# A change to a kernel

A Trainium2 kernel in raw Bass. Each change is traced through the code before it is run; then its result is given, and at the end why.

## The reference

~~~python
import numpy as np
import jax
import jax.numpy as jnp
def _softmax(x, axis=-1):
    return jax.nn.softmax(x, axis=axis)
def _gelu(x):
    return jax.nn.gelu(x, approximate=True)
def _silu(x):
    return jax.nn.silu(x)
def _sigmoid(x):
    return jax.nn.sigmoid(x)
def _layernorm(x, axis=-1, eps=1e-5):
    m = jnp.mean(x, axis=axis, keepdims=True)
    v = jnp.var(x, axis=axis, keepdims=True)
    return (x - m) / jnp.sqrt(v + eps)
def _scatter_add(tgt, idx, src, axis=0):
    return tgt.at[idx].add(src)
def _segment_sum(src, seg, n):
    return jax.ops.segment_sum(src, seg, n)
kernel_name = 'mk_adj_resnorm_d1_adj_64_16c427'
def setup_inputs(seed: int = 0):
    np.random.seed(seed)
    _w = jnp.asarray
    def _rec_inputs():
        import jax
        import jax.numpy as jnp
        _gk = jax.random.key(seed)
        x = -9.806e-05 + 1 * jax.random.normal(jax.random.fold_in(_gk, 1), (8192, 64), jnp.float32)
        _a = jax.random.bernoulli(jax.random.fold_in(_gk, 2), 0.00195312, (8192, 8192))
        _a = jnp.logical_or(_a, jnp.swapaxes(_a, -1, -2))
        _a = jnp.logical_or(_a, jnp.eye(8192, dtype=bool))
        _af = _a.astype(jnp.float32)
        adj = _af
        return x, adj
    x, adj = _rec_inputs()
    def _L0_gnn_setup():
        import jax, jax.numpy as jnp
        import numpy as np
        N, D_IN, D_OUT = (8192, 64, 64)
        MAX_NEIGH = 100
        DECAY = 0.5
        key = jax.random.key(seed)
        k1, k2, k3, k4 = jax.random.split(key, 4)
        stdv = 1.0 / np.sqrt(D_OUT)
        inputs = {'input': jax.random.normal(k1, (N, D_IN), dtype=jnp.float32), 'adj': jax.random.randint(k2, (N, N), 0, 2).astype(jnp.float32), 'weight': jax.random.uniform(k3, (D_IN, D_OUT), minval=-stdv, maxval=stdv, dtype=jnp.float32), 'bias': jax.random.uniform(k4, (D_OUT,), minval=-stdv, maxval=stdv, dtype=jnp.float32)}
        return inputs
    _L0_gnn_all = _L0_gnn_setup()
    _L0_gnn_in = {k: v for k, v in _L0_gnn_all.items() if k in ('weight', 'bias', )}
    del _L0_gnn_all
    return {
        "x": x,
        "adj": adj,
        "L0_gnn_weight": _L0_gnn_in["weight"],
        "L0_gnn_bias": _L0_gnn_in["bias"],
    }
def reference(x, adj, L0_gnn_weight, L0_gnn_bias):
    import jax
    import jax.numpy as jnp
    def _L0_gnn_ref(input, adj, weight, bias):
        import jax, jax.numpy as jnp
        import numpy as np
        N, D_IN, D_OUT = (8192, 64, 64)
        MAX_NEIGH = 100
        DECAY = 0.5
        support = input @ weight
        mask = (adj != 0).astype(support.dtype)
        rank = jnp.cumsum(mask, axis=1)
        deg = rank[:, -1:]
        k = jnp.minimum(deg, float(MAX_NEIGH))
        pos = rank - (deg - k)
        w = mask * jnp.where(pos > 0, DECAY ** (k - pos), 0.0)
        out = w @ support + bias
        return out
    x = _layernorm(x + _L0_gnn_ref(x, adj, L0_gnn_weight, L0_gnn_bias), axis=-1)
    return x
_drawn_inputs = setup_inputs
def setup_inputs(seed=0):
    import zlib
    import numpy as np
    out = dict(_drawn_inputs(seed))
    spreads = {}
    factors = {}
    for name, (base, spread) in spreads.items():
        noise = np.random.default_rng([zlib.crc32(name.encode()), seed]).standard_normal(out[name].shape)
        drawn = base * np.exp(spread * noise) if base else spread * noise
        out[name] = jnp.asarray(drawn.astype(out[name].dtype))
    for name, factor in factors.items():
        out[name] = (out[name] * factor).astype(out[name].dtype)
    return out
~~~

## The kernel

This version passes the check below. Parts that the changes do not touch are left out, as marked.

~~~python
def bass_decayed_graph_layernorm(nc, x_columns, adj_blocks, weight, bias, out):
    from contextlib import ExitStack
    from concourse import mybir
    fp32, bf16, fp16 = mybir.dt.float32, mybir.dt.bfloat16, mybir.dt.float16
    u16, i32 = mybir.dt.uint16, mybir.dt.int32
    ALU = mybir.AluOpType
    ACT = mybir.ActivationFunctionType
    AX = mybir.AxisListType
    P = 128
    D, N = x_columns.shape
    GROUPS, BLOCKS, ROWS = adj_blocks.shape[1], adj_blocks.shape[3], adj_blocks.shape[4]
    CHAINS = 2
    CS = range(CHAINS)
    SLABS = N // (ROWS * CHAINS)
    PAIRS = N // P // 2
    STEPS = SLABS * PAIRS
    BANK = 512
    HALVES = ROWS // BANK
    TILES = ROWS // P
    HI, LO, OVER = 0, 1, 2
    UNITS = 4
    MASKS = 7
# ... lines 23 to 30 stand in the diff
    MAX_NEIGH = 100
    OWN = 128
    START = 255
    SPENT = START - MAX_NEIGH
    ABSENT = OWN + SPENT
    ONE = (134 << 7) - 128
    SMALL = 127 - MAX_NEIGH
    TOP = 14
    BIAS, MANTISSA = 127, 23
    EPS = 1e-5
    HALF = N // 2
# ... lines 42 to 49 stand in the diff
        def sb(name, shape, dt):
            return ctx.enter_context(nc.sbuf_tensor(name, shape, dt))
        def pb(name, shape, dt):
            return ctx.enter_context(nc.psum_tensor(name, shape, dt))
        def sem(name):
# ... lines 55 to 75 stand in the diff
        sup_left = sb("sup_left", [P, CHAINS, PARTS, D], fp16)
        left_unscaled = sb("left_unscaled", [P, D], fp32)
        count_hi = sb("count_hi", [P, P], bf16)
# ... lines 79 to 85 stand in the diff
        halves = [sb(f"halves{c}", [P, TILES, 6], fp32) for c in CS]
        moments = [sb(f"moments{c}", [P, TILES, 2], fp32) for c in CS]
# ... lines 88 to 112 stand in the diff
        bias_loaded = sem("bias_loaded")
        x_left_made = sem("x_left_made")
        sup_summed = sem("sup_summed")
        left_summed = sem("left_summed")
        step_kept = sem("step_kept")
        left_kept = sem("left_kept")
        scale_steps = sem("scale_steps")
        largest_found = sem("largest_found")
        turned_made = sem("turned_made")
        scales_spread = sem("scales_spread")
        scales_made = sem("scales_made")
# ... lines 124 to 135 stand in the diff
        left_weighed = sem("left_weighed")
        summed = [sem(f"summed{c}") for c in CS]
        sums_copied = [sem(f"sums_copied{c}") for c in CS]
        turns_made = [sem(f"turns_made{c}") for c in CS]
        norm_steps = [sem(f"norm_steps{c}") for c in CS]
        inverted = [sem(f"inverted{c}") for c in CS]
        stored = [sem(f"stored{c}") for c in CS]
        stored_last = [sem(f"stored_last{c}") for c in CS]
        def number(b, i):
            return 2 * i + (b == HI)
        rounds = []
        for i in range(STEPS):
            rounds += [(LO, i), (HI, i)]
            if i > 0 and i % PAIRS == 0:
                rounds.append((OVER, i // PAIRS - 1))
        rounds.append((OVER, SLABS - 1))
        def chains_of(b, i):
            return (1, 0) if b == LO and i > 1 and i % PAIRS == 1 else (0, 1)
        units = [(c, i, TWO) for i in range(0, STEPS - TWO, TWO) for c in CS]
        units += [(c, i, 1) for i in range(STEPS - TWO, STEPS) for c in CS]
        unit_of = {(c, i + k): (u, k) for u, (c, i, pairs) in enumerate(units) for k in range(pairs)}
        masks_made = [(i + k, c) for c, i, pairs in units for k in range(pairs)]
# ... lines 158 to 168 stand in the diff
        def _(sp):
            def load(u):
                c, i, pairs = units[u]
                if u >= UNITS:
                    c_before, i_before, pairs_before = units[u - UNITS]
                    sp.wait_ge(mask_ready[c_before], i_before + pairs_before)
                g, k = divmod(i, TWO)
# ... lines 176 to 198 stand in the diff
                  .then_inc(stored_last[c], 16)
            for c in CS:
                sp.wait_ge(stored[c], (SLABS - 1) * 16)
                sp.wait_ge(stored_last[c], 16)
        @block.gpsimd
        def _(pool):
            def step(made):
                made.then_inc(const_steps, 1)
            step(pool.memset(count_hi[:, :], 0.0))
            step(pool.memset(count_lo[:, :], 0.0))
# ... lines 209 to 234 stand in the diff
                               base=-D, pattern=[[-1, D]], channel_multiplier=1).then_inc(consts_made, 1)
            pool.memset(ones_f[:, :], 1.0).then_inc(consts_made, 1)
# ... lines 237 to 280 stand in the diff
                    .then_inc(inverted[c], 1)
            def store(slab, c):
# ... lines 283 to 301 stand in the diff
                    if slab > 0 and n == NORM_LAST[c]:
                        store(slab - 1, c)
            for c in CS:
# ... lines 305 to 315 stand in the diff
            act.wait_ge(left_summed, 1)
# ... lines 317 to 323 stand in the diff
                act.activation(wts_left[:, :].bitcast(u16), count[0][:, :], ACT.Relu,
                               bias=shift[:, 1:2], scale=float(OWN)).then_inc(left_weighed, 1)
# ... lines 326 to 335 stand in the diff
            for b, i in rounds:
                if b == OVER:
                    weigh_left(i)
                    continue
                for c in chains_of(b, i):
                    weigh(b, i, c)
                if i == 0 and b == HI:
                    act.wait_ge(scales_made, 1)
# ... lines 344 to 352 stand in the diff
            for c in CS:
                copy_sums(SLABS - 1, c)
        @block.vector
        def _(dve):
            def compare(i, c):
                j, (u, k) = i % MASKS, unit_of[c, i]
# ... lines 359 to 373 stand in the diff
                if i % PAIRS == 0:
                    dve.wait_ge(consts_made, CONSTS)
                    dve.tensor_scalar(of, of, start[WINDOW, 0:1], None, ALU.subtract).then_inc(carried[c], 1)
# ... lines 377 to 414 stand in the diff
            def take_scales():
                dve.wait_ge(scales_spread, 1)
# ... lines 417 to 442 stand in the diff
                for t in range(TILES):
                    now = dve.bn_stats(halves[c][:, t, :], y[c][:, t, :])
                now.then_inc(norm_steps[c], 1)
                dve.wait_ge(norm_steps[c], slab * NORM + STATS)
                for t in range(TILES):
                    now = dve.bn_aggr(moments[c][:, t, :], halves[c][:, t, :])
                now.then_inc(norm_steps[c], 1)
                dve.wait_ge(norm_steps[c], slab * NORM + MOMENTS)
                dve.tensor_scalar(var[c][:, :], moments[c][:, :, 1], EPS, None, ALU.add)\
                   .then_inc(norm_steps[c], 1)
            def norm_last(slab, c):
                dve.wait_ge(norm_steps[c], slab * NORM + VAR)
                dve.tensor_tensor(y[c][:, :, :], y[c][:, :, :],
                                  moments[c][:, :, 0:1].broadcast_to([P, TILES, D]), ALU.subtract)\
                   .then_inc(norm_steps[c], 1)
                dve.wait_ge(norm_steps[c], slab * NORM + CENTRED)
                dve.wait_ge(inverted[c], slab + 1)
# ... lines 460 to 486 stand in the diff
                lower_left(c)
            for i in range(STEPS):
                slab, n = divmod(i, PAIRS)
                wanted = compared_by(min(i + 1, STEPS - 1))
                for c in CS:
                    if i > 1:
# ... lines 493 to 507 stand in the diff
                        norm_first(slab - 1, c)
# ... lines 509 to 517 stand in the diff
                norm_first(SLABS - 1, c)
            for c in CS:
                norm_last(SLABS - 1, c)
        @block.tensor
        def _(pe):
            mm = nc.tensor.matmul
            def halves_of(t):
                return [t[:, h * BANK:(h + 1) * BANK] for h in range(HALVES)]
            def count_pair(b, i, c):
                m = mask[i % MASKS]
                counts = halves_of(count[c])
                if number(b, i) > 0:
                    pe.wait_ge(wts_ready[c], number(b, i))
                if b == LO:
                    if c == 0 and i > 1 and i % PAIRS == 1:
                        pe.wait_ge(left_weighed, i // PAIRS)
                    pe.wait_ge(mask_ready[c], i + 1)
                    for h in range(HALVES):
                        mm(counts[h], count_lo[:, :], m[:, LO, c, h * BANK:(h + 1) * BANK],
                           start=True, stop=False)
                    pe.wait_ge(carried[c], i + 1)
                for h in range(HALVES):
                    now = mm(counts[h], (count_all if b == LO else count_hi)[:, :],
                             m[:, HI, c, h * BANK:(h + 1) * BANK], start=b == HI, stop=True)
# ... lines 542 to 569 stand in the diff
                for h, sums_of in enumerate(halves_of(acc[c])):
# ... lines 571 to 582 stand in the diff
                if b == LO:
                    if n == 0:
                        return [(HI, i - 1)] if i > 0 else []
                    return [] if n == 1 else [(LO, i - 2), (HI, i - 2)] if n == 2 else [(HI, i - 1)]
# ... lines 587 to 607 stand in the diff
                    count_left_over(i)
                    continue
                for c in chains_of(b, i):
                    count_pair(b, i, c)
# ... lines 612 to 631 stand in the diff
    import concourse.bacc as bacc
    import numpy as np
    from concourse import mybir
    from concourse.bass_utils import run_bass_kernel_spmd
    P, GROUP, ROWS = 128, 4, 1024
    x, adj = np.asarray(inputs["x"]), np.asarray(inputs["adj"])
    n = x.shape[0]
    adj_blocks = adj.T.reshape(n // (P * GROUP), GROUP, P, n // ROWS, ROWS)[::-1, ::-1].transpose(3, 0, 2, 1, 4)
    laid_out = {
        "x_columns": x.T,
        "adj_blocks": adj_blocks,
        "weight": np.asarray(inputs["L0_gnn_weight"]),
        "bias": np.asarray(inputs["L0_gnn_bias"]),
# ... lines 645 to 651 left out
    out_shape = (n // ROWS, P, ROWS // P, x.shape[1])
# ... lines 653 to 656 left out
~~~

## The check

Each version is built for the chip and then run in the instruction-level simulator with its race detector on. The run must end, and the outputs must be finite and agree with the reference within bounds. A version can fail by a data race, a semaphore race, a deadlock, NaN or inf, wrong values, a read of memory that it has not written, or a refusal by the build. The simulator fills memory that was never written with NaN and refuses most reads of bytes that still belong to an earlier tile.

## Change 1, to the kernel above

~~~diff
--- before.py
+++ after.py
@@ -23,8 +23,7 @@
     AHEAD = [4, 3, 2, 1]
     TWO = 2
     WINDOW = slice(96, 128)
-    X_LOAD, X_MASK = 20, 28
-    WTS = 6
+    WTS = 3
     TAKE, NORM_FIRST, NORM_LAST = 2, (4, 6), (6, 8)
     PARTS = 2
     assert PARTS * D == P
@@ -42,8 +41,9 @@
     PREP = BANK // D
     PREPS = N // P // PREP
     KEPT = 5
-    CONSTS = 11
-    LEFT = 2 * PAIRS
+    CONSTS = 14
+    LEFT = 2 * PAIRS * CHAINS
+    assert LEFT == P
     ADDED, TURNED, STATS, MOMENTS, VAR, CENTRED, SCALED = range(1, 8)
     NORM = SCALED
     with ExitStack() as ctx:
@@ -55,21 +55,23 @@
             return ctx.enter_context(nc.semaphore(name))
         adj_ring = [sb(f"adj_ring{r}", [P, BLOCKS, ROWS], fp32) for r in range(UNITS)]
         mask = [sb(f"mask{i}", [P, 2, CHAINS, ROWS], bf16) for i in range(MASKS)]
-        left = sb("left", [P, ROWS], bf16)
-        rows = [sb(f"rows{i}", [P, ROWS], bf16) for i in range(2)]
-        wts = [[sb(f"wts{c}_{i}", [P, ROWS], bf16) for i in range(WTS)] for c in CS]
+        mask_rows = [sb(f"mask_rows{i}", [P, ROWS], bf16) for i in range(2)]
+        left_before = [sb(f"left_before{i}", [P, ROWS], bf16) for i in range(2)]
+        wts = [sb(f"wts{i}", [P, 2, CHAINS, ROWS], bf16) for i in range(WTS)]
         wts_left = sb("wts_left", [P, ROWS], bf16)
         x_cols = sb("x_cols", [P, HALF], fp32)
-        x_left = sb("x_left", [P, CHAINS, LEFT], fp32)
-        w_sb = sb("w_sb", [P, D], fp32)
-        largest = sb("largest", [P, PREPS + 1], fp32)
+        x_left = sb("x_left", [P, 2, PAIRS, 2, CHAINS], fp32)
+        w_both = sb("w_both", [P, 2, D], fp32)
+        largest = sb("largest", [P, PREPS], fp32)
         largest_row = sb("largest_row", [P, 1], fp32)
         exponent = sb("exponent", [1, 4], fp32)
-        scales = sb("scales", [P, 3], fp32)
+        scales = sb("scales", [P, 2 + CHAINS], fp32)
         ident = sb("ident", [P, P], fp32)
         both_parts = sb("both_parts", [P, D], fp32)
+        of_half = sb("of_half", [P, CHAINS, D], fp32)
         ones_f = sb("ones_f", [1, P], fp32)
         but_last = sb("but_last", [1, P], fp32)
+        of_chain = sb("of_chain", [1, CHAINS, P], fp32)
         shift = sb("shift", [P, 2], fp32)
         start = sb("start", [P, 1], fp32)
         support = sb("support", [P, PAIRS, 2, PARTS, D], fp16)
@@ -79,7 +81,8 @@
         count_lo = sb("count_lo", [P, P], bf16)
         count_all = sb("count_all", [P, P], bf16)
         count_left = sb("count_left", [P, P], bf16)
-        count_rows = sb("count_rows", [P, P], bf16)
+        count_before = sb("count_before", [P, P], bf16)
+        count_last = [sb(f"count_last{c}", [P, P], bf16) for c in CS]
         bias_sb = sb("bias_sb", [P, 1], fp32)
         sums = [sb(f"sums{c}", [P, ROWS], fp32) for c in CS]
         y = [sb(f"y{c}", [P, TILES, D], fp32) for c in CS]
@@ -88,25 +91,28 @@
         var = [sb(f"var{c}", [P, TILES], fp32) for c in CS]
         inv = [sb(f"inv{c}", [P, TILES], fp32) for c in CS]
         minus_half = sb("minus_half", [P, TILES], fp32)
-        left_adj = sums[1]
         count = [pb(f"count{c}", [P, ROWS], fp32) for c in CS]
         acc = [pb(f"acc{c}", [P, ROWS], fp32) for c in CS]
         prep_bank = [t[:, h * BANK:(h + 1) * BANK] for t in count + acc for h in range(HALVES)]
         kept = [t[:, h * BANK:(h + 1) * BANK] for t in sums for h in range(HALVES)]
         kept.append(y[0][:, :, :].rearrange("p t d -> p (t d)"))
-        left_bank, turned, spread_scales = acc[0][:, 0:D], acc[0][0:1, P:2 * P], acc[0][:, 2 * P:2 * P + 3]
-        prep_steps = [(quarter, b) for first in (0, 1) for b in (LO, HI) for quarter in (first, first + 2)]
+        left_bank, turned = acc[0][:, 0:D], acc[0][0:1, P:2 * P]
+        spread_scales = acc[0][:, 2 * P:2 * P + 2 + CHAINS]
+        prep_steps = [(b, n) for n in range(0, PAIRS // 2, 4) for b in (LO, HI)]
         def of_step(s, part):
-            quarter, b = prep_steps[s]
-            return support[:, quarter * PREP:(quarter + 1) * PREP, b, part, :]
+            b, n = prep_steps[s]
+            return support[:, :, b, part, :].rearrange("p (q n) d -> p q n d", q=2)[:, :, n:n + 4, :]
         def unscaled(s):
-            return (kept[s] if s < KEPT else prep_bank[s]).rearrange("p (t d) -> p t d", d=D)
-        all_scale, up_scale, down_scale = scales[:, 0:1], scales[:, 2:3], scales[:, 1:2]
-        def left_rows(c):
-            return slice(c * LEFT, (c + 1) * LEFT)
+            return (kept[s] if s < KEPT else prep_bank[s]).rearrange("p (n q d) -> p q n d", q=2, d=D)
+        down_scale, up_scale = scales[:, 0:1], scales[:, 1:2]
+        def turned_to(slab, c):
+            return acc[c][:, 0:BANK] if slab < SLABS - 1 else count[1][:, c * BANK:(c + 1) * BANK]
+        def left_scale(c):
+            return scales[:, 2 + c:3 + c]
         const_steps = sem("const_steps")
         consts_made = sem("consts_made")
         tables_made = sem("tables_made")
+        w_cleared = sem("w_cleared")
         rows_cleared = sem("rows_cleared")
         w_loaded = sem("w_loaded")
         cols_loaded = sem("cols_loaded")
@@ -124,12 +130,10 @@
         sup_upper = sem("sup_upper")
         sup_lower = sem("sup_lower")
         adj_loaded = [sem(f"adj_loaded{r}") for r in range(UNITS)]
-        left_loaded = sem("left_loaded")
         mask_ready = [sem(f"mask_ready{c}") for c in CS]
-        left_ready = sem("left_ready")
         carried = [sem(f"carried{c}") for c in CS]
-        last_kept = sem("last_kept")
-        row_saved = [sem(f"row_saved{i}") for i in range(MASKS)]
+        mask_rows_saved = [sem(f"mask_rows_saved{i}") for i in range(MASKS)]
+        left_before_saved = [sem(f"left_before_saved{i}") for i in range(WTS)]
         counted = [sem(f"counted{c}") for c in CS]
         wts_ready = [sem(f"wts_ready{c}") for c in CS]
         left_counted = sem("left_counted")
@@ -158,11 +162,8 @@
         def compared_by(i):
             j = min(STEPS, i + AHEAD[min(i // PAIRS, SLABS - 1)]) - 1
             return max(masks_made.index((j, c)) for c in CS) + 1
-        def x_of(slab, c):
-            part, column = divmod((c * SLABS + slab) * ROWS, HALF)
-            return slice(part * D, (part + 1) * D), column
-        def bias_rows(c):
-            return slice((1 - c) * D, (2 - c) * D)
+        def uses(k, i, ring, saved=False):
+            return len([j for j in range(k, i, ring) if not (saved and j % PAIRS == PAIRS - 1)])
         of_groups = adj_blocks.rearrange("s g p b r -> (s g) p b r")
         block = ctx.enter_context(nc.Block())
         @block.sync
@@ -176,23 +177,9 @@
                 sp.dma_start(adj_ring[u % UNITS][:, 0:2 * pairs, :],
                              of_groups[c * SLABS * GROUPS + g, :, 2 * k:2 * (k + pairs), :])\
                   .then_inc(adj_loaded[u % UNITS], 16)
-            def load_left(slab):
-                if slab > 0:
-                    sp.wait_ge(turns_made[1], slab)
-                else:
-                    sp.wait_ge(sup_lower, PREPS)
-                for c in CS:
-                    for k in range(2):
-                        for b, p in ((HI, P - 1), (LO, 0)):
-                            sp.dma_start(left_adj[4 * c + 2 * k + b::8, :],
-                                         adj_blocks[c * SLABS + slab, :, p, 2 * k + b, :])\
-                              .then_inc(left_loaded, 16)
-            sp.dma_start(x_cols[:, :], x_columns.rearrange("d (h n) -> h d n", n=HALF))\
-              .then_inc(cols_loaded, 16)
+            sp.dma_start(x_cols[:, :], x_columns.rearrange("d (h n) -> (d h) n", h=2)).then_inc(cols_loaded, 16)
             for u in range(len(units)):
                 load(u)
-                if u % PAIRS == X_LOAD:
-                    load_left(u // PAIRS)
             for c in CS:
                 sp.wait_ge(norm_steps[c], SLABS * NORM)
                 sp.dma_start(out[c * SLABS + SLABS - 1, :, :, :], y[c][:, :, :])\
@@ -209,26 +196,30 @@
             step(pool.memset(count_all[:, :], -1.0))
             step(pool.memset(ident[:, :], 0.0))
             step(pool.memset(both_parts[:, :], 0.0))
+            step(pool.memset(of_half[:, :, :], 0.0))
             step(pool.memset(but_last[:, :], 1.0))
+            step(pool.memset(of_chain[:, :, :], 0.0))
             step(pool.memset(shift[:, :], -float(OWN * ABSENT)))
             step(pool.memset(start[:, :], 0.0))
-            step(pool.memset(x_left[:, :, :], 0.0))
-            pool.wait_ge(const_steps, 9)
-            for t, later in ((count_hi, 0), (count_lo, 1)):
+            step(pool.memset(x_left[:, :, :, :, :], 0.0))
+            pool.wait_ge(const_steps, 11)
+            for t in (count_hi, count_lo):
                 step(pool.affine_select(out=t[:, :], in_=t[:, :], compare_op=ALU.is_ge, fill=-1.0,
-                                        base=later, pattern=[[1, P]], channel_multiplier=-1))
+                                        base=0, pattern=[[1, P]], channel_multiplier=-1))
             step(pool.affine_select(out=both_parts[:, :], in_=both_parts[:, :], compare_op=ALU.not_equal, fill=1.0,
                                     base=0, pattern=[[-1, D]], channel_multiplier=1))
-            pool.wait_ge(const_steps, 12)
-            for t, later in ((count_hi, 0), (count_lo, 1)):
+            pool.wait_ge(const_steps, 14)
+            for t in (count_hi, count_lo):
                 step(pool.affine_select(out=t[:, :], in_=t[:, :], compare_op=ALU.not_equal,
-                                        fill=float(OWN), base=-later, pattern=[[-1, P]],
-                                        channel_multiplier=1))
-            pool.wait_ge(const_steps, 14)
-            pool.memset(count_hi[:, P - 1:P], 0.0).then_inc(consts_made, 1)
-            pool.memset(count_lo[:, P - 1:P], -1.0 / OWN).then_inc(consts_made, 1)
-            pool.memset(count_all[:, P - 1:P], -1.0 / OWN).then_inc(consts_made, 1)
+                                        fill=float(OWN), base=0, pattern=[[-1, P]], channel_multiplier=1))
+            pool.wait_ge(const_steps, 16)
+            for t in (count_hi, count_lo, count_all):
+                pool.memset(t[:, P - 1:P], -1.0 / OWN).then_inc(consts_made, 1)
             pool.memset(but_last[0:1, P - 1:P], 0.0).then_inc(consts_made, 1)
+            for c in CS:
+                pool.memset(of_chain[0:1, c, c::CHAINS], 1.0).then_inc(consts_made, 1)
+                pool.affine_select(out=of_half[:, c, :], in_=of_half[:, c, :], compare_op=ALU.not_equal, fill=1.0,
+                                   base=-c, pattern=[[-2, D]], channel_multiplier=1).then_inc(consts_made, 1)
             pool.affine_select(out=ident[:, :], in_=ident[:, :], compare_op=ALU.not_equal, fill=1.0,
                                base=0, pattern=[[-1, P]], channel_multiplier=1).then_inc(consts_made, 1)
             pool.affine_select(out=both_parts[:, :], in_=both_parts[:, :], compare_op=ALU.not_equal, fill=1.0,
@@ -237,44 +228,34 @@
             pool.memset(minus_half[:, :], -0.5).then_inc(consts_made, 1)
             pool.affine_select(out=shift[:, 0:1], in_=shift[:, 0:1], compare_op=ALU.not_equal, fill=float(ONE),
                                base=1 - P, pattern=[[0, 1]], channel_multiplier=1).then_inc(consts_made, 1)
+            for c in CS:
+                step(pool.affine_select(out=shift[:, 1:2], in_=shift[:, 1:2], compare_op=ALU.not_equal,
+                                        fill=float(OWN * ((OWN + 1) * START - ABSENT)),
+                                        base=-(4 * (PAIRS - 1) + c), pattern=[[0, 1]], channel_multiplier=1))
+                pool.wait_ge(const_steps, 17 + c)
             pool.affine_select(out=start[:, :], in_=start[:, :], compare_op=ALU.not_equal, fill=float(START),
                                base=1 - P, pattern=[[0, 1]], channel_multiplier=1).then_inc(consts_made, 1)
-            pool.memset(sup_left[:, :, :, :], 0.0).then_inc(consts_made, 1)
-            for t in rows:
-                pool.memset(t[:, :], 0.0).then_inc(rows_cleared, 1)
             pool.wait_ge(consts_made, CONSTS)
             pool.wait_ge(cols_loaded, 16)
-            for c in CS:
-                for h in range(2):
-                    if c + h > 0:
-                        pool.wait_ge(x_left_made, 2 * c + h)
-                    pool.tensor_copy(x_left[h * D:(h + 1) * D, c, h * PAIRS:(h + 1) * PAIRS]
-                                     .rearrange("d (k a) -> d k a", a=2),
-                                     x_cols[h * D:(h + 1) * D, :]
-                                     .rearrange("d (k a) -> d k a", a=2 * P)[:, :, ::2 * P - 1])\
-                        .then_inc(x_left_made, 1)
-            pool.wait_ge(x_left_made, 4)
-            step(pool.memset(count_left[:, :], 0.0))
-            step(pool.memset(count_rows[:, :], 0.0))
-            steps = 16
-            pool.wait_ge(const_steps, steps)
+            for h in range(2):
+                for b in (HI, LO):
+                    column = (1 - b) * P + P - 1
+                    pool.tensor_copy(x_left[:, h, h * PAIRS // 2:(h + 1) * PAIRS // 2, b, :],
+                                     x_cols[:, column::2 * P].rearrange("p (k c) -> p k c", c=1)
+                                     .broadcast_to([P, PAIRS // 2, CHAINS])).then_inc(x_left_made, 1)
+            for t in [count_left, count_before] + count_last:
+                step(pool.memset(t[:, :], 0.0))
+            pool.wait_ge(const_steps, 22)
             def fill(at, value, base, pattern):
-                step(pool.affine_select(out=at, in_=at, compare_op=ALU.not_equal, fill=value,
-                                        base=base, pattern=pattern, channel_multiplier=1))
-            for c in CS:
-                own = count_left[:, left_rows(c)].rearrange("p (k a) -> p k a", a=4)
-                by_pair = count_rows[:, left_rows(c)].rearrange("p (k a) -> p k a", a=2)
-                for at, value, base, pattern in (
-                        (own, OWN + 1.0, 5 - P - 4 * c, [[8, GROUPS], [1, 4]]),
-                        (own[:, 1:GROUPS, 0], 1.0, 8 - P - 4 * c, [[8, GROUPS - 1]]),
-                        (own[:, :, 2], 1.0, 6 - P - 4 * c, [[8, GROUPS]]),
-                        (by_pair[:, :, 1], -1.0, 2 - LEFT - c, [[2, PAIRS]]),
-                        (by_pair[:, 1:PAIRS, 0], -1.0, 2 - LEFT - c, [[2, PAIRS - 1]]),
-                        (by_pair[:, 0:1, 0], 1.0, -(95 + 32 * c), [[0, 1]])):
-                    fill(at, value, base, pattern)
-                    steps += 1
-                    pool.wait_ge(const_steps, steps)
-            pool.memset(minus_half[:, :], -0.5).then_inc(tables_made, 1)
+                return pool.affine_select(out=at, in_=at, compare_op=ALU.not_equal, fill=value,
+                                          base=base, pattern=pattern, channel_multiplier=1)
+            of_pair = count_before.rearrange("p (k b c) -> p k b c", b=2, c=CHAINS)
+            step(fill(of_pair[:, 0:PAIRS - 1, HI, :], OWN + 1.0, -4 - 2 * LO, [[-4, PAIRS - 1], [-1, CHAINS]]))
+            pool.wait_ge(const_steps, 23)
+            fill(of_pair[:, 1:PAIRS, LO, :], 1.0, -4, [[-4, PAIRS - 1], [-1, CHAINS]]).then_inc(tables_made, 1)
+            fill(count_left[:, :], float(OWN), 0, [[-1, P]]).then_inc(tables_made, 1)
+            for c in CS:
+                fill(count_last[c][:, 2 * LO + c:2 * LO + c + 1], 1.0, 1 - P, [[0, 1]]).then_inc(tables_made, 1)
             def invert(slab, c):
                 pool.wait_ge(norm_steps[c], slab * NORM + VAR)
                 pool.tensor_tensor(inv[c][:, :], var[c][:, :], minus_half[:, :], ALU.pow)\
@@ -283,19 +264,28 @@
                 pool.wait_ge(norm_steps[c], slab * NORM + SCALED)
                 pool.dma_start(out[c * SLABS + slab, :, :, :], y[c][:, :, :])\
                     .then_inc(stored[c], 16)
-            def save_row(i):
+            def at_pair(t, n):
+                k = PAIRS - 1 - n
+                return t[4 * k:4 * k + 4, :]
+            def save_mask_rows(i):
                 slab, n = divmod(i, PAIRS)
                 if n == 0 and slab >= 2:
                     pool.wait_ge(left_counted, slab - 1)
-                if i == 0:
-                    pool.wait_ge(rows_cleared, 2)
                 for c in CS:
                     pool.wait_ge(carried[c], i + 1)
-                pool.dma_start(rows[slab % 2][CHAINS * n:CHAINS * (n + 1), :],
-                               mask[i % MASKS][P - 1:P, HI, :, :]).then_inc(row_saved[i % MASKS], 16)
+                pool.dma_start(at_pair(mask_rows[slab % 2], n), mask[i % MASKS][P - 1:P, :, :, :])\
+                    .then_inc(mask_rows_saved[i % MASKS], 16)
+            def save_left_before(i):
+                slab, n = divmod(i, PAIRS)
+                for c in CS:
+                    pool.wait_ge(wts_ready[c], number(HI, i) + 1)
+                pool.dma_start(at_pair(left_before[slab % 2], n), wts[i % WTS][P - 1:P, :, :, :])\
+                    .then_inc(left_before_saved[i % WTS], 16)
             for i in range(STEPS):
                 slab, n = divmod(i, PAIRS)
-                save_row(i)
+                save_mask_rows(i)
+                if n > 0:
+                    save_left_before(i - 1)
                 for c in CS:
                     if slab > 0 and n == NORM_FIRST[c]:
                         invert(slab - 1, c)
@@ -305,11 +295,10 @@
                 invert(SLABS - 1, c)
         @block.scalar
         def _(act):
+            act.wait_ge(w_cleared, 1)
             for h in range(2):
-                act.dma_start(w_sb[h * D:(h + 1) * D, :], weight).then_inc(w_loaded, 16)
-            for h in range(2):
-                act.dma_start(bias_sb[h * D:(h + 1) * D, :], bias.rearrange("(d a) -> d a", a=1))\
-                   .then_inc(bias_loaded, 16)
+                act.dma_start(w_both[h::2, 1 - h, :], weight).then_inc(w_loaded, 16)
+            act.dma_start(bias_sb[D:P, :], bias.rearrange("(d a) -> d a", a=1)).then_inc(bias_loaded, 16)
             for s in range(KEPT):
                 act.wait_ge(sup_summed, s + 1)
                 act.activation(kept[s], prep_bank[s], ACT.Copy).then_inc(step_kept, 1)
@@ -317,7 +306,9 @@
             act.activation(left_unscaled[:, :], left_bank, ACT.Copy).then_inc(left_kept, 1)
             def weigh(b, i, c):
                 act.wait_ge(counted[c], number(b, i) + 1)
-                act.activation(wts[c][number(b, i) % WTS][:, :].bitcast(u16), count[c][:, :], ACT.Relu,
+                if b == LO and i >= WTS and uses(i % WTS, i, WTS, True):
+                    act.wait_ge(left_before_saved[i % WTS], 16 * uses(i % WTS, i, WTS, True))
+                act.activation(wts[i % WTS][:, b, c, :].bitcast(u16), count[c][:, :], ACT.Relu,
                                bias=shift[:, 0:1], scale=float(OWN)).then_inc(wts_ready[c], 1)
             def weigh_left(slab):
                 act.wait_ge(left_counted, slab + 1)
@@ -326,10 +317,9 @@
             def copy_sums(slab, c):
                 act.wait_ge(summed[c], slab + 1)
                 if slab == 0:
-                    act.wait_ge(bias_loaded, 32)
-                of = bias_rows(c)
-                act.activation(sums[c][of, :], acc[c][of, :], ACT.Identity, bias=bias_sb[of, 0:1],
-                               scale=scales[of, 1:2]).then_inc(sums_copied[c], 1)
+                    act.wait_ge(bias_loaded, 16)
+                act.activation(sums[c][D:P, :], acc[c][D:P, :], ACT.Identity, bias=bias_sb[D:P, 0:1],
+                               scale=down_scale[D:P, :]).then_inc(sums_copied[c], 1)
             def make_upper(s):
                 act.activation(of_step(s, 0), unscaled(s), ACT.Copy, scale=up_scale).then_inc(sup_upper, 1)
             act.wait_ge(consts_made, CONSTS)
@@ -344,9 +334,8 @@
                     for s in range(PREPS):
                         make_upper(s)
                     for c in CS:
-                        of = left_rows(c)
-                        act.activation(sup_left[of, c, 0, :], left_unscaled[of, :], ACT.Copy,
-                                       scale=scales[of, 0:1]).then_inc(sup_upper, 1)
+                        act.activation(sup_left[:, c, 0, :], left_unscaled[:, :], ACT.Copy,
+                                       scale=left_scale(c)).then_inc(sup_upper, 1)
                 if b == LO and i > 1 and i % PAIRS == 1:
                     for c in CS:
                         copy_sums(i // PAIRS - 1, c)
@@ -359,15 +348,10 @@
                 if i >= MASKS:
                     for d in CS:
                         dve.wait_ge(counted[d], number(HI, i - MASKS) + 1)
-                    dve.wait_ge(row_saved[j], (i // MASKS) * 16)
+                    dve.wait_ge(mask_rows_saved[j], (i // MASKS) * 16)
                 dve.wait_ge(adj_loaded[u % UNITS], (u // UNITS + 1) * 16)
                 dve.tensor_scalar(mask[j][:, :, c, :], adj_ring[u % UNITS][:, 2 * k:2 * k + 2, :],
                                   0.0, None, ALU.not_equal).then_inc(mask_ready[c], 1)
-            def compare_left(slab):
-                dve.wait_ge(left_loaded, (slab + 1) * 128)
-                if slab > 0:
-                    dve.wait_ge(left_counted, slab)
-                dve.tensor_scalar(left[:, :], left_adj[:, :], 0.0, None, ALU.not_equal).then_inc(left_ready, 1)
             def carry(i, c):
                 of = mask[i % MASKS][WINDOW, HI, c, :]
                 dve.wait_ge(mask_ready[c], i + 1)
@@ -377,38 +361,28 @@
                 else:
                     e = number(LO, i - 1)
                     dve.wait_ge(wts_ready[c], e + 1)
-                    dve.tensor_tensor(of, of, wts[c][e % WTS][WINDOW, :], ALU.subtract).then_inc(carried[c], 1)
-            def keep_last(slab, c):
-                e = number(LO, (slab + 1) * PAIRS - 1)
-                dve.wait_ge(wts_ready[c], e + 1)
-                dve.wait_ge(rows_cleared, 2)
-                dve.tensor_copy(rows[slab % 2][64 + 32 * c:96 + 32 * c, :], wts[c][e % WTS][WINDOW, :])\
-                   .then_inc(last_kept, 1)
+                    dve.tensor_tensor(of, of, wts[(i - 1) % WTS][WINDOW, LO, c, :], ALU.subtract).then_inc(carried[c], 1)
             def find_largest(s):
                 if s < KEPT:
                     dve.wait_ge(step_kept, s + 1)
                 else:
                     dve.wait_ge(sup_summed, s + 1)
-                dve.tensor_reduce(largest[:, s:s + 1], unscaled(s), AX.XY, ALU.max,
-                                  apply_absolute_value=True).then_inc(scale_steps, 1)
-            def find_largest_left():
-                dve.wait_ge(left_kept, 1)
-                dve.tensor_reduce(largest[:, PREPS:PREPS + 1], left_unscaled[:, :], AX.X, ALU.max,
+                dve.tensor_reduce(largest[:, s:s + 1], kept[s] if s < KEPT else prep_bank[s], AX.X, ALU.max,
                                   apply_absolute_value=True).then_inc(scale_steps, 1)
             def find_scales():
-                dve.wait_ge(scale_steps, PREPS + 1)
+                dve.wait_ge(scale_steps, PREPS)
                 dve.tensor_reduce(largest_row[:, :], largest[:, :], AX.X, ALU.max).then_inc(largest_found, 1)
                 dve.wait_ge(turned_made, 1)
                 dve.tensor_reduce(exponent[:, 0:1], turned, AX.X, ALU.max).then_inc(scale_steps, 1)
-                dve.wait_ge(scale_steps, PREPS + 2)
+                dve.wait_ge(scale_steps, PREPS + 1)
                 bits = exponent[:, :].bitcast(i32)
                 dve.tensor_scalar(bits[:, 1:2], bits[:, 0:1], 255 << MANTISSA, None, ALU.bitwise_and)\
                    .then_inc(scale_steps, 1)
-                dve.wait_ge(scale_steps, PREPS + 3)
+                dve.wait_ge(scale_steps, PREPS + 2)
                 least = TOP << MANTISSA
                 dve.tensor_scalar(bits[:, 3:4], bits[:, 1:2], float(least), float((SMALL - TOP) << MANTISSA),
                                   ALU.max, ALU.add).then_inc(scale_steps, 1)
-                dve.wait_ge(scale_steps, PREPS + 4)
+                dve.wait_ge(scale_steps, PREPS + 3)
                 dve.tensor_scalar(bits[:, 2:3], bits[:, 3:4], -1.0,
                                   float((2 * BIAS + SMALL) << MANTISSA), ALU.mult, ALU.add)\
                    .then_inc(scale_steps, 1)
@@ -417,26 +391,25 @@
                 dve.tensor_copy(scales[:, :], spread_scales).then_inc(scales_made, 1)
             def lower(s):
                 dve.wait_ge(sup_upper, s + 1)
-                dve.scalar_tensor_tensor(out=of_step(s, 1), in0=unscaled(s), scalar=up_scale,
-                                         in1=of_step(s, 0), op0=ALU.mult, op1=ALU.subtract)\
-                   .then_inc(sup_lower, 1)
+                for q in range(2):
+                    now = dve.scalar_tensor_tensor(out=of_step(s, 1)[:, q, :, :], in0=unscaled(s)[:, q, :, :],
+                                                   scalar=up_scale, in1=of_step(s, 0)[:, q, :, :],
+                                                   op0=ALU.mult, op1=ALU.subtract)
+                now.then_inc(sup_lower, 1)
             def lower_left(c):
-                of = left_rows(c)
                 dve.wait_ge(sup_upper, PREPS + 1 + c)
-                dve.scalar_tensor_tensor(out=sup_left[of, c, 1, :], in0=left_unscaled[of, :],
-                                         scalar=scales[of, 0:1], in1=sup_left[of, c, 0, :],
+                dve.scalar_tensor_tensor(out=sup_left[:, c, 1, :], in0=left_unscaled[:, :],
+                                         scalar=left_scale(c), in1=sup_left[:, c, 0, :],
                                          op0=ALU.mult, op1=ALU.subtract).then_inc(sup_lower, 1)
-            def add_x(slab, c):
-                of, column = x_of(slab, c)
+            def copy_sums(slab, c):
                 dve.wait_ge(summed[c], slab + 1)
-                dve.scalar_tensor_tensor(out=sums[c][of, :], in0=acc[c][of, :], scalar=scales[of, 1:2],
-                                         in1=x_cols[of, column:column + ROWS], op0=ALU.mult, op1=ALU.add)\
+                dve.tensor_scalar(sums[c][0:D, :], acc[c][0:D, :], down_scale[0:D, :], None, ALU.mult)\
                    .then_inc(norm_steps[c], 1)
             def take_turned(slab, c):
                 dve.wait_ge(turns_made[c], slab + 1)
                 if slab > 0:
                     dve.wait_ge(stored[c], slab * 16)
-                dve.tensor_copy(y[c][:, :, :], acc[c][:, 0:BANK].rearrange("p (t d) -> p t d", d=D))\
+                dve.tensor_copy(y[c][:, :, :], turned_to(slab, c).rearrange("p (t d) -> p t d", d=D))\
                    .then_inc(norm_steps[c], 1)
             def norm_first(slab, c):
                 dve.wait_ge(norm_steps[c], slab * NORM + TURNED)
@@ -460,27 +433,31 @@
                 dve.tensor_tensor(y[c][:, :, :], y[c][:, :, :],
                                   inv[c][:, :].rearrange("p (t a) -> p t a", a=1).broadcast_to([P, TILES, D]),
                                   ALU.mult).then_inc(norm_steps[c], 1)
+            dve.memset(w_both[:, :, :], 0.0).then_inc(w_cleared, 1)
+            for t in left_before:
+                dve.memset(t[0:4, :], 0.0).then_inc(rows_cleared, 1)
             done = 0
             def compare_upto(wanted):
                 nonlocal done
                 while done < wanted:
                     compare(*masks_made[done])
                     done += 1
+            for s in range(2):
+                find_largest(s)
             compare_upto(2)
-            for s in range(4):
+            for s in range(2, KEPT):
                 find_largest(s)
             compare_upto(3)
             for c in CS:
                 carry(0, c)
+            find_largest(KEPT)
             compare_upto(4)
-            for s in range(4, PREPS):
+            for s in range(KEPT + 1, PREPS):
                 find_largest(s)
-            find_largest_left()
             find_scales()
             for c in CS:
                 carry(1, c)
             take_scales()
-            compare_upto(6)
             for s in range(PREPS):
                 lower(s)
             for c in CS:
@@ -493,15 +470,10 @@
                         carry(i, c)
                     if c == 0:
                         compare_upto(min(wanted, done + (wanted - done) // 2))
-                if slab > 0 and n == 0:
-                    for c in CS:
-                        keep_last(slab - 1, c)
                 compare_upto(wanted)
-                if n == X_MASK:
-                    compare_left(slab)
                 for c in CS:
                     if slab > 0 and n == 1:
-                        add_x(slab - 1, c)
+                        copy_sums(slab - 1, c)
                     if slab > 0 and n == TAKE:
                         take_turned(slab - 1, c)
                     if slab > 0 and n == NORM_FIRST[c]:
@@ -509,9 +481,7 @@
                     if slab > 0 and n == NORM_LAST[c]:
                         norm_last(slab - 1, c)
             for c in CS:
-                keep_last(SLABS - 1, c)
-            for c in CS:
-                add_x(SLABS - 1, c)
+                copy_sums(SLABS - 1, c)
             for c in CS:
                 take_turned(SLABS - 1, c)
             for c in CS:
@@ -542,28 +512,33 @@
                 now.then_inc(counted[c], 1)
             def count_left_over(slab):
                 pe.wait_ge(wts_ready[0], number(HI, min((slab + 1) * PAIRS, STEPS - 1)) + 1)
-                pe.wait_ge(tables_made, 1)
-                pe.wait_ge(left_ready, slab + 1)
-                pe.wait_ge(last_kept, CHAINS * (slab + 1))
+                pe.wait_ge(tables_made, 2 + CHAINS)
+                last = (slab + 1) * PAIRS - 1
+                pe.wait_ge(wts_ready[1], number(HI, last) + 1)
+                pe.wait_ge(rows_cleared, 2)
                 for k in range(MASKS):
-                    pe.wait_ge(row_saved[k], len(range(k, (slab + 1) * PAIRS, MASKS)) * 16)
-                for h, counts in enumerate(halves_of(count[0])):
-                    mm(counts, count_left[:, :], left[:, h * BANK:(h + 1) * BANK], start=True, stop=False)
-                for h, counts in enumerate(halves_of(count[0])):
-                    now = mm(counts, count_rows[:, :], rows[slab % 2][:, h * BANK:(h + 1) * BANK],
-                             start=False, stop=True)
+                    pe.wait_ge(mask_rows_saved[k], uses(k, last + 1, MASKS) * 16)
+                for k in range(WTS):
+                    pe.wait_ge(left_before_saved[k], uses(k, last, WTS, True) * 16)
+                for table, moved in ((count_left, mask_rows[slab % 2]), (count_before, left_before[slab % 2])):
+                    for h, counts in enumerate(halves_of(count[0])):
+                        mm(counts, table[:, :], moved[:, h * BANK:(h + 1) * BANK],
+                           start=table is count_left, stop=False)
+                for c in CS:
+                    for h, counts in enumerate(halves_of(count[0])):
+                        now = mm(counts, count_last[c][:, :], wts[last % WTS][:, HI, c, h * BANK:(h + 1) * BANK],
+                                 start=False, stop=c == CHAINS - 1)
                 now.then_inc(left_counted, 1)
             def add_up(b, i, c):
                 slab, n = divmod(i, PAIRS)
-                e = number(b, i)
                 if i == 0:
                     pe.wait_ge(sup_lower, PREPS + CHAINS)
-                pe.wait_ge(wts_ready[c], e + 1)
+                pe.wait_ge(wts_ready[c], number(b, i) + 1)
                 if b == LO and n == 0 and slab > 0:
                     pe.wait_ge(norm_steps[c], (slab - 1) * NORM + TURNED)
                 for h, sums_of in enumerate(halves_of(acc[c])):
                     mm(sums_of, support[:, n, b, :, :].rearrange("p s d -> p (s d)"),
-                       wts[c][e % WTS][:, h * BANK:(h + 1) * BANK],
+                       wts[i % WTS][:, b, c, h * BANK:(h + 1) * BANK],
                        start=b == LO and n == 0, stop=False, skip_group_check=True)
             def add_up_left(slab, c):
                 pe.wait_ge(left_weighed, slab + 1)
@@ -571,12 +546,19 @@
                     now = mm(sums_of, sup_left[:, c, :, :].rearrange("p s d -> p (s d)"),
                              wts_left[:, h * BANK:(h + 1) * BANK], start=False, stop=True, skip_group_check=True)
                 now.then_inc(summed[c], 1)
+            def turn_x(slab, c):
+                for t in range(TILES):
+                    column = slab * ROWS + t * P
+                    mm(turned_to(slab, c)[:, t * D:(t + 1) * D], x_cols[:, column:column + P], of_half[:, c, :],
+                       start=t == 0, stop=False, skip_group_check=True)
             def turn_sums(slab, c):
                 pe.wait_ge(sums_copied[c], slab + 1)
                 pe.wait_ge(norm_steps[c], slab * NORM + ADDED)
+                if slab < SLABS - 1:
+                    turn_x(slab, c)
                 for t in range(TILES):
-                    now = mm(acc[c][:, t * D:(t + 1) * D], sums[c][:, t * P:(t + 1) * P], both_parts[:, :],
-                             start=True, stop=True)
+                    now = mm(turned_to(slab, c)[:, t * D:(t + 1) * D], sums[c][:, t * P:(t + 1) * P],
+                             both_parts[:, :], start=False, stop=True, skip_group_check=True)
                 now.then_inc(turns_made[c], 1)
             def added_after(b, i):
                 n = i % PAIRS
@@ -587,21 +569,18 @@
                 return [] if n < 2 else [(LO, i - 1), (HI, i - 1), (LO, i)] if n == 2 else [(LO, i)]
             pe.wait_ge(w_loaded, 32)
             pe.wait_ge(cols_loaded, 16)
-            for s in range(0, PREPS, 2):
-                for t in range(PREP):
-                    for now in (s, s + 1):
-                        quarter, b = prep_steps[now]
-                        part, tile = divmod(N // P - 1 - 2 * (quarter * PREP + t) - b, HALF // P)
-                        part = slice(part * D, (part + 1) * D)
-                        column = tile * P + (1 if b == LO else 0)
-                        last = mm(prep_bank[now][:, t * D:(t + 1) * D], x_cols[part, column:column + P],
-                                  w_sb[part, :], start=True, stop=True)
-                        if t == PREP - 1:
-                            last.then_inc(sup_summed, 1)
+            for s, (b, n) in enumerate(prep_steps):
+                for t in range(4):
+                    column = HALF - (2 * (n + t) + b + 1) * P
+                    now = mm(prep_bank[s][:, t * P:(t + 1) * P], x_cols[:, column:column + P],
+                             w_both[:, :, :].rearrange("p q d -> p (q d)"), start=True, stop=True)
+                now.then_inc(sup_summed, 1)
             pe.wait_ge(x_left_made, 4)
             pe.wait_ge(step_kept, KEPT)
-            mm(left_bank, x_left[:, :, :].rearrange("p c k -> p (c k)"), w_sb[:, :], start=True, stop=True)\
-                .then_inc(left_summed, 1)
+            for h in range(2):
+                now = mm(left_bank, x_left[:, h, :, :, :].rearrange("p k b c -> p (k b c)"), w_both[:, 1 - h, :],
+                         start=h == 0, stop=h == 1)
+            now.then_inc(left_summed, 1)
             pe.wait_ge(consts_made, CONSTS)
             for b, i in rounds:
                 if b == OVER:
@@ -612,20 +591,26 @@
                     for of in added_after(b, i):
                         add_up(*of, c)
                 if (b, i) == (LO, 0):
+                    pe.wait_ge(left_kept, 1)
                     pe.wait_ge(largest_found, 1)
                     nc.tensor.transpose(turned, largest_row[:, :], ident[:, :]).then_inc(turned_made, 1)
                 if (b, i) == (HI, 0):
-                    pe.wait_ge(scale_steps, PREPS + 5)
-                    mm(spread_scales[:, 0:2], ones_f[:, :], exponent[:, 2:4], start=True, stop=True)
-                    mm(spread_scales[:, 2:3], but_last[:, :], exponent[:, 2:3], start=True, stop=True)\
+                    pe.wait_ge(scale_steps, PREPS + 4)
+                    mm(spread_scales[:, 0:1], ones_f[:, :], exponent[:, 3:4], start=True, stop=True)
+                    for c in CS:
+                        mm(spread_scales[:, 2 + c:3 + c], of_chain[:, c, :], exponent[:, 2:3], start=True, stop=True)
+                    mm(spread_scales[:, 1:2], but_last[:, :], exponent[:, 2:3], start=True, stop=True)\
                         .then_inc(scales_spread, 1)
                 if i > 1 and i % PAIRS == 1:
                     for c in CS:
                         (add_up_left if b == LO else turn_sums)(i // PAIRS - 1, c)
             for c in CS:
                 add_up(HI, STEPS - 1, c)
+            pe.wait_ge(wts_ready[1], number(HI, STEPS - 1) + 1)
+            turn_x(SLABS - 1, 0)
             for c in CS:
                 add_up_left(SLABS - 1, c)
+            turn_x(SLABS - 1, 1)
             for c in CS:
                 turn_sums(SLABS - 1, c)
 def kernel(**inputs):
~~~

### Trace

**Step 1, hunks in order.**
- Constants: `WTS` 6 to 3, `CONSTS` 14, `LEFT` 128.
- Buffers: `left`, `rows` give way to `mask_rows`, `left_before`; `wts` becomes three `[P,2,CHAINS,ROWS]` tiles; new `w_both`, `of_half`, `of_chain`, `count_before`, `count_last`; `scales` is 4 wide.
- Views: `of_step`, `unscaled`, `turned_to`, `left_scale`.
- Semaphores: `w_cleared`, `mask_rows_saved`, `left_before_saved`; `left_loaded`, `left_ready`, `last_kept`, `row_saved` go.
- SP: `x_cols` layout `(d h)`; `load_left` removed.
- Pool: constant tables, `x_left` copies, the row saves.
- ACT: weight loads, `weigh`, `copy_sums`.
- DVE: `carry`, scale counts, split `lower`, `copy_sums`, startup order.
- PE: `count_left_over`, `turn_x`, `turn_sums`, prep matmuls, tail.

**Step 2, space.** Here SLABS=4, PAIRS=32, STEPS=128, PREPS=8. Large tiles in KiB: ring 64, masks 56, two row stores 8, `wts` 24, `wts_left` 2, `x_cols` 16, `support` 16, `sums` 8, `y` 4, so 198 = 202752 B. Small ones: `x_left` 1024, `w_both` 512, `ident` 512, `both_parts` 256, `of_half` 512, `ones_f` 512, `but_last` 512, `of_chain` 1024, `sup_left` 512, `left_unscaled` 256, seven bf16 tables 1792, `halves` 384, `moments` 128, `var`+`inv` 128, `minus_half` 32, the rest 84: 8180 B. The total is 210932 against about 208 KiB usable, by the Trainium skill's SBUF page. About 2 KB remain, and rounding tiny tiles to 32 B costs under 200. It fits.

**Step 3, constant counts.** `const_steps` before the first wait: hi, lo, all, ident, both_parts, of_half, but_last, of_chain, shift, start, x_left = 11. Then 14, then 16. The shift selects reach 17 and 18, each waited. Four table memsets reach 22, the HI fill 23. `consts_made`: 3+1+4 (of_chain, of_half), ident, both_parts, ones_f, minus_half, shift, start = 14. `tables_made`: 1+1+2 = `2 + CHAINS`. All agree. The final `shift[:,1:2]` writes are waited before `start` issues, so 14 covers them.

**Step 4, support layout.** Partition 2d+h holds half h. `w_both[h::2, 1-h]` puts W for half 1 in q=0 and for half 0 in q=1; the zeros come from the DVE memset, `w_cleared`, then the DMA. For s=0, b=HI, t=0, column is 4096-128, in-half tile 31: q=0 is tile 63 (pair 0), q=1 is tile 31 (pair 16). `of_step` splits 32 pairs as (q n). At n=12, t=3, LO, column is 4096-32*128=0: tiles 32 and 0, pairs 15 and 31. Correct. ACT uses partition plus three free dimensions; DVE splits over q, one PSUM tensor input at most. Legal.

**Step 5, does removing the LO shift lose a node?** `count_hi` and `count_lo` now both have -1 for later rows, 128 on the diagonal, -1/128 in column 127. HI row 127 of the mask holds m-rem. In LO, column 127 gives rem minus both tiles; in HI, rem minus HI's tile. ACT adds 17024, which read as bf16 equals rem for 128 to 255. Nodes 127 of both tiles are left over, and `but_last` zeroes their support rows. Products with those finite weights are zero.

**Step 6, the leftovers.** Row order is (k b c), k=31-n, in `x_left`, `at_pair` and the tables. `x_left` takes columns 255 (HI) and 127 (LO) with step 256, 16 per half. HI of pair k: 128(m-rem) plus 129 rem from row 4(k+1)+2+c, where base -6 points. For k=31 there is no earlier row; shift rows 124+c add 128*129*255. LO of pair k: 128m plus row 4k+c, which is rem after HI. For k=0 LO, `count_last[c]` takes row 127 of `wts[last % WTS][:, HI, c]` to column 2+c. 129 and all m-rem are exact in bf16. The weights agree with the reference.

**Step 7, are unwritten rows read?** `left_before` gets n=0..30 only; rows 0:4 (k=0) are the gap. `dve.memset(t[0:4, :], 0.0)` with `pe.wait_ge(rows_cleared, 2)` fills them. `mask_rows` gets all 32 pairs.

**Step 8, the `wts` ring.** Slot 1 holds pairs 1, 4, ..., 31, 34. At i=3 ACT waits `left_before_saved[0]` ≥16. At i=34, `uses(1,34,3,True)` counts 1..28, ten saves, 160; pair 31 is unsaved but read by OVER 0, which PE issues before (LO,33), and `counted` at 34 comes later; PE matmuls complete in program order. HI 31 is added after LO 32, pair 32 after LO 34, slot 2 rewritten at 35. `carry(i+2)` follows `carry(i)` on DVE. The ring holds.

**Step 9, DMA semaphores.** Could a later save fill an earlier wait? The next save on `mask_rows_saved[j]` needs `compare(i+7)`, which waited the full earlier count; `left_before_saved` is fenced by ACT likewise. Slab 2 rewrites row stores after `left_counted` ≥1. No early count.

**Step 10, prep banks.** `left_bank`, `turned`, `spread_scales` lie in acc[0] bank 0 after `step_kept` 5. The transpose now waits `left_kept`, replacing the removed `find_largest_left`. `scale_steps`: 8+1+1+1+1=12=PREPS+4. Columns: 0 down, 1 up, 2+c per chain; ACT and DVE names match. `sup_left` is written whole, so its memset is not missed.

**Step 11, turning.** For slab<3, `turn_x` follows `sums_copied` and ADDED. Its t=0 start clears the bank's bits, so later slices overwrite; `turn_sums` then accumulates. This matches the PSUM page's idiom of one start per bank. ACT reads partitions 64-127 and DVE 0-63 of acc: different quadrants. For slab 3, count[1] is used after `wts_ready[1]` 256; c=0 and c=1 take separate banks, so `take_turned(3,0)` beside `turn_sums(3,1)` does not collide. x column slab*1024+t*128 in half c matches chain c.

**Step 12, deadlock.** ACT at LO i needs the save of i-3, issued by Pool in iteration i-2 after `carried` i-1, which needs `mask_ready` of i-2 and LO i-3; the save itself also waits for HI i-3. Pool at n=4 waits for `norm_first`; DVE reaches it after comparing pair i+4 at most, needing mask save i-3, already issued. OVER 0 needs saves up to 31 and 30, issued by i=31. Startup: `compare_upto(4)` covers pairs 0 and 1; the loop at i=0 compares further before `carry(2)`. No cycle appears.

**Step 13, unwaited Pool writes.** The four `x_left` copies no longer wait on each other, and the `of_chain` memsets interleave. Their elements are disjoint, and each Q7 core serves its own partitions. No shared byte exists.

**Step 14, weighing.** The riskiest new access is PE's read of `left_before` and of pair 31 in `wts` in `count_left_over`; the `rows_cleared`, `left_before_saved`, `wts_ready[0]` and `wts_ready[1]` waits close it. Residual risk lies in strided disjoint writes under the detector, and the narrow space. The forecast is a pass.

Verdict before the run: it passes the check (chance of passing: 83 in 100).

### Result

The version passed the check. It also gave the right result on a Trainium2 chip.

## Why change 1 passed

A near version failed with a data race:

~~~text
PsumBankConflict: PSUM bank conflict (core 0): PE WRITE(acc0) and the earlier Activation READ(acc0) both use PSUM bank 4, partitions 0-31, and nothing orders them: the earlier instruction is Activation instruction #9 and engine PE is only synchronized with Activation instructions through #8.
Prior Instruction I-1212 : ACT Activation wait:S[left_summed]>=1 out=[dt.float32@left_unscaled_set:[[64, 128], [1, 64]]] in=[dt.float32@acc0_set:[[1024, 128], [1, 64]], 0, 1, 0] func=ActivationFunctionType.Copy  update:S[left_kept]++1
[cut]
~~~

From that version to this one:

~~~diff
--- before.py
+++ after.py
@@ -114,4 +114,5 @@
         tables_made = sem("tables_made")
         w_cleared = sem("w_cleared")
+        rows_cleared = sem("rows_cleared")
         w_loaded = sem("w_loaded")
         cols_loaded = sem("cols_loaded")
@@ -434,4 +435,6 @@
                                   ALU.mult).then_inc(norm_steps[c], 1)
             dve.memset(w_both[:, :, :], 0.0).then_inc(w_cleared, 1)
+            for t in left_before:
+                dve.memset(t[0:4, :], 0.0).then_inc(rows_cleared, 1)
             done = 0
             def compare_upto(wanted):
@@ -513,4 +516,5 @@
                 last = (slab + 1) * PAIRS - 1
                 pe.wait_ge(wts_ready[1], number(HI, last) + 1)
+                pe.wait_ge(rows_cleared, 2)
                 for k in range(MASKS):
                     pe.wait_ge(mask_rows_saved[k], uses(k, last + 1, MASKS) * 16)
@@ -547,5 +551,5 @@
                     column = slab * ROWS + t * P
                     mm(turned_to(slab, c)[:, t * D:(t + 1) * D], x_cols[:, column:column + P], of_half[:, c, :],
-                       start=True, stop=False, skip_group_check=True)
+                       start=t == 0, stop=False, skip_group_check=True)
             def turn_sums(slab, c):
                 pe.wait_ge(sums_copied[c], slab + 1)
@@ -588,4 +592,5 @@
                         add_up(*of, c)
                 if (b, i) == (LO, 0):
+                    pe.wait_ge(left_kept, 1)
                     pe.wait_ge(largest_found, 1)
                     nc.tensor.transpose(turned, largest_row[:, :], ident[:, :]).then_inc(turned_made, 1)
~~~

The easiest place to break is the first PSUM bank of `acc[0]`. ACT copies `left_bank` out of it and increments `left_kept`; PE then transposes `largest_row` into `turned`, which lies in the same bank. In the earlier kernel DVE's `find_largest_left` waited for `left_kept`, and `find_scales` waited for `PREPS + 1`, so `largest_found` also implied that ACT's copy was done. Change 1 removes that reduction and lowers the wait to `PREPS`. `largest_found` now says nothing about `left_kept`.

The new `pe.wait_ge(left_kept, 1)` before the transpose restores the order. The near version lacks it. Its message names ACT #9, the copy that waits for `left_summed` and updates `left_kept`, with PE synchronized only through #8. The PE write is likely the transpose, since the message does not print it; partitions 0-31 fit `acc[0][0:1, P:2 * P]`.

The deciding rule is in the message and in the PSUM page of the Trainium skill: two engines on one bank and quadrant must be ordered, even at different columns. The other differing lines, `rows_cleared` and `start=t == 0`, guard other places; no run shown isolates them.

The trace in hindsight. The forecast was right, and step 10 decided it: it names the `left_kept` wait as the replacement for `find_largest_left`, which is what the near version's conflict shows.

Step 4 is false in "For s=0, b=HI, t=0": `prep_steps` lists LO first, so s=0 is (LO, 0) with column 4096-256=3840. The HI case with column 3968 is s=1. The pairing of tiles and pairs it derives still holds.

The other counts recompute: 210932 bytes, 14 constants, `scale_steps` 12, ten saves for 160, and `wts_ready[1]` 256. The result settles the two doubts left in step 14: the space fits, and the detector accepts the strided disjoint writes.

To carry over. When a change removes a reduction or copy that stood between two engines' uses of one PSUM bank, list the semaphores it waited on and check that the next writer of that bank still waits for each, directly or through another engine.
